# A change to a kernel

A Trainium2 kernel in raw Bass. Each change is traced through the code before it is run; then its result is given, and at the end why.

## The inputs

From the reference program:

~~~python
kernel_name = 'mk_xattn_ffn_d2_seqx_r4_99bfd0'
~~~

The reference program's inputs, by name, type and shape:

~~~text
x: float32 [8, 256, 256]
ctx_1024: float32 [8, 256, 256]
L0_xattn_in_proj_w: float32 [768, 256]
L0_xattn_in_proj_b: float32 [768]
L0_xattn_out_w: float32 [256, 256]
L0_xattn_out_b: float32 [256]
L0_ffn_router_w: float32 [16, 256]
L0_ffn_gate_up_w: float32 [16, 256, 512]
L0_ffn_down_w: float32 [16, 256, 256]
L0_ffn_shared_gate_w: float32 [512, 256]
L0_ffn_shared_up_w: float32 [512, 256]
L0_ffn_shared_down_w: float32 [256, 512]
L1_xattn_Wq: float32 [256, 256]
L1_xattn_bq: float32 [256]
L1_xattn_Wk: float32 [256, 256]
L1_xattn_bk: float32 [256]
L1_xattn_Wv: float32 [256, 256]
L1_xattn_bv: float32 [256]
L1_xattn_Wo: float32 [256, 256]
L1_xattn_bo: float32 [256]
L1_ffn_W_router: float32 [256, 8]
L1_ffn_b_router: float32 [8]
L1_ffn_W1: float32 [8, 256, 1024]
L1_ffn_b1: float32 [8, 1024]
L1_ffn_W2: float32 [8, 1024, 256]
L1_ffn_b2: float32 [8, 256]
~~~

## The kernel

This version passes the check below. Parts that the changes do not touch are left out, as marked.

~~~python
from contextlib import ExitStack
import concourse.bass as bass
from concourse import mybir
def xattn_moe_program(nc, a, out):
    F32, BF16, F16 = mybir.dt.float32, mybir.dt.bfloat16, mybir.dt.float16
    U32, I32 = mybir.dt.uint32, mybir.dt.int32
    ALU, ACT, AX = mybir.AluOpType, mybir.ActivationFunctionType, mybir.AxisListType
    ds = bass.ds
    P = 128
    N, D = a["x"].shape
    T = N // P
    KD = D // P
    TC = 4
    CW = TC * P
    NC = T // TC
# ... lines 16 to 23 left out
    SCALE = float(HD) ** -0.5
    EPS = 1e-5
    V1 = HD + 1
    KV = [1, 2]
    NE = [16, 8]
    NS = [47, 39]
    QUAD = 4
    SPREAD = [[0, 1, 3, 4, 4], [0, 2, 3, 4, 5, 7, 8]]
    GROUPS = NC
    SH = 512
    SHB = SH // P
    UPW = [512, 1024]
    HK = [2, 8]
    WCOL = [KD * UPW[l] + HK[l] * D for l in range(2)]
    PIECES = 16
    PER = [PIECES // e for e in NE]
    PCOL = [WCOL[l] // PER[l] for l in range(2)]
    WS = 64.0
    HS = [64.0, 1.0]
    PASSES = [(0, 0), (1, 0), (0, 1)]
    assert all(s * P >= 2 * N + (e - 1) * (P - 1) for s, e in zip(NS, NE))
    STEPS = lambda n: [1 << i for i in range((n - 1).bit_length())]
    ctx = ExitStack()
    with ctx:
        def sb(name, shape, dt=F32):
            return ctx.enter_context(nc.sbuf_tensor(name, shape, dt))
        def sem(name):
            return ctx.enter_context(nc.semaphore(name))
        def dram(name, shape, dt):
# ... lines 53 to 59 stand in the diff
        iota_e = consts[:, 3 * P:3 * P + 16]
        iota_c = consts[:, 3 * P + 16:3 * P + 32]
        iota_s = consts[:, 3 * P + 32:3 * P + 32 + 48]
        arena = sb("arena", [P, 38656])
        k_stack, q_stack = (arena[:, w:w + 8192].bitcast(F16).rearrange("p (h t) -> p h t", h=H // 2) for w in (0, 8192))
        k_parts, q_parts = ([arena[:, w + 1024 * u:w + 1024 * (u + 1)].bitcast(F16).rearrange("p (s m t) -> p s m t", s=PARTS, m=KD)
                             for u in range(2)] for w in (16384, 18432))
        arena2, arena3, arena4 = arena[:, 24576:28672], arena[:, 28672:33024], arena[:, 33024:38656]
        xn_all = [[arena[:, w + 1024 * c:w + 1024 * (c + 1)].rearrange("p (t d) -> p t d", t=TC) for c in range(NC)] for w in (16384, 12288)]
        EARLY = (NC - 1) * TC
        early_stats = arena[:, 20992:20992 + 6 * EARLY].rearrange("p (t n) -> p t n", n=6)
        early_mean_var = arena[:, 21088:21088 + 2 * EARLY].rearrange("p (t n) -> p t n", n=2)
        early_var, early_std, early_rstd = (arena[:, 21120 + 16 * i:21120 + 16 * i + EARLY] for i in range(3))
        wts_bytes = arena[:, :].bitcast(mybir.dt.uint8)
        wts = [arena[:, 0:PIECES * PCOL[l]].bitcast(F16).rearrange("p (q c) -> p q c", c=PCOL[l]) for l in range(2)]
        INV_AT = [16896, 8192]
        inv_col = [arena[:, w:w + 2048].bitcast(F16).rearrange("p (i b) -> p i b", b=P) for w in INV_AT]
        inv_one = [arena[:, w + 2048:w + 2048 + T * S].bitcast(F16).rearrange("p (i s) -> p i s", s=S) for w, S in zip(INV_AT, NS)]
        inv_two = [arena[:, w + 2048 + T * S:w + 2048 + 3 * T * S].bitcast(F16).rearrange("p (i v s) -> p i v s", v=2, s=S)
                   for w, S in zip(INV_AT, NS)]
        y_got = [arena[:, w:w + 2 * TC * D].rearrange("p (i t d) -> p i t d", i=2, t=TC) for w in (20480, 22528, 33024, 36608)]
        probs = [arena2[:, 1024 * i:1024 * (i + 1)] for i in range(4)]
        sh_hid = [arena2[:, 2048 * u:2048 * (u + 1)].rearrange("p (m t) -> p m t", m=SHB) for u in range(2)]
        v_all = arena3[:, 0:T * H * V1].rearrange("p (t h c) -> p t h c", t=T, h=H)
        xs = [[arena3[:, 1024 * c + 512 * part:1024 * c + 512 * (part + 1)].bitcast(F16).rearrange("p (k t) -> p k t", k=KD)
               for part in range(2)] for c in range(NC)]
        ctxT = arena2[:, 0:4096].rearrange("p (k t) -> p k t", k=KD)
        bvo = sb("bvo", [P, 2, D])
        att = sb("att", [P, D])
# ... lines 89 to 100 left out
        y_rows = [arena4[:, 4608 + 256 * u:4864 + 256 * u] for u in range(4)]
        RESULTS = [4, 2]
# ... lines 103 to 115 left out
        att_w = sb("att_w", [P, 4, KD, D])
# ... lines 117 to 123 left out
        up_home = sb("up_home", [P, 2, KD, D])
# ... lines 125 to 129 left out
        bqk_raw, bqk = sb("bqk_raw", [P, 2, KD]), sb("bqk", [P, 2, KD])
        far = arena4[0:16, 3072:3584].bitcast(F16)
        stats = sb("stats", [P, TC, 6])
        mean_var = sb("mean_var", [P, TC, 2])
        var_eps, std, rstd = (sb(n, [P, TC]) for n in ("var_eps", "std", "rstd"))
        neg_max = [sb(f"neg_max{u}", [P, H]) for u in range(2)]
        neg_maxT = sb("neg_maxT", [H, P], F16)
        att_raw = arena[:, 20480:20992]
        inv_den = sb("inv_den", [P, H, 1])
        logits = sb("logits", [P, T, 16])
        top = sb("top", [P, T, 8])
        top_i = sb("top_i", [P, T, 8], U32)
        idx_f = sb("idx_f", [P, 2, T, 1])
        scratch = [arena[:, 16896:19456], arena[:, 14336:16384]]
        hots = [[scratch[l][:, T * NE[l] * i:T * NE[l] * (i + 1)] for i in range(6)] for l in range(2)]
        over2 = [scratch[l][:, T * NE[l] * 6:(T * 6 + 16) * NE[l]].rearrange("p (e c) -> p e c", c=16) for l in range(2)]
        tiles_e, end0, end1, base = (sb(n, [P, 16]) for n in ("tiles_e", "end0", "end1", "base"))
        slot_f = sb("slot_f", [P, 2, T])
        slot = sb("slot", [P, 2, T], I32)
        le2 = [scratch[l][:, (T * 6 + 16) * NE[l]:(T * 6 + 16 + NS[l]) * NE[l]].rearrange("p (s e) -> p s e", e=NE[l]) for l in range(2)]
        exp_f = sb("exp_f", [P, 48])
        expert = sb("expert", [P, 48], I32)
        packed_f = sb("packed_f", [P, 48])
        packed = sb("packed", [P, 48], I32)
        gates = sb("gates", [P, T, 2])
        gap = sb("gap", [P, T])
        iota_b, pcol = sb("iota_b", [P, P], F16), sb("pcol", [P, 1])
        minus = sb("minus", [P, P], F16)
        inv_val = sb("inv_val", [P, 2 * T, 2], F16)
# ... lines 159 to 164 stand in the diff
        bank = ctx.enter_context(nc.psum_tensor("bank", [P, 8, 512], F32))
        trT = bank[:, 0:2]
        kP, vP, qP = bank[:, 2:4], bank[:, 4:6], bank[:, 6:8]
        mx = [bank[:, 0], bank[:, 1]]
        sc = [bank[:, 2:4], bank[:, 4:6]]
        attP, misc = bank[:, 6], bank[:, 7]
        spare = bank[:, 4]
        rP = [bank[:, 6], bank[:, 7]]
        trR = bank[:, 4:6]
        posP, cntP = bank[:, 4], bank[:, 5]
        invP, gateP = cntP, posP
        sgP, suP = [bank[:, 0], bank[:, 1]], [bank[:, 2], bank[:, 3]]
        sdP = bank[:, 6:8]
        lowP = [bank[:, 0:2], bank[:, 2:4]]
        upP = [bank[:, 2 * u:2 * u + 2] for u in range(2)]
        yP = [bank[:, 4 + u, 0:D] for u in range(2)]
        rowsTP = [bank[:, 6 + u, 0:D] for u in range(2)]
        once = {n: sem(n) for n in ("consts_in", "ones_set", "far_set", "far_in", "w_in", "wqk_in", "wqk_ready", "gates_ready", "cnt_mm", "iota_ready", "bias_step", "sum_in")}
        x_in = [sem(f"x_in{c}") for c in range(min(NC, 2))]
        def block_sems(l):
            names = """var_ready sd_ready xn_ready bo_added k_mm v_mm tr_mm q_mm k_hi xT_ready q_hi
                kparts_ready qparts_ready v_ready chunk_step
                max_mm max_read nmt_mm nm_ready shift_in sc_mm exp_done pv_mm raw_ready ott_mm norm_step
                norm_done at_mm atT_ready op_mm x_att
                r_mm lg_ready xn_kept
                step routed
                w_hi w_lo xt_mm rows_hi rowsT_ready up_mm hid_a hidT_ready dn_mm y_ready x_ffn""".split()
            s = {n: sem(f"{n}_{l}") for n in names}
# ... lines 193 to 200 left out
            for n in ("rows_in",) + (("b1_in", "b2_in") if l else ("gathered",)):
                s[n] = [sem(f"{n}{u}_{l}") for u in range(2)]
            s["y_stored"] = [sem(f"y_stored{u}_{l}") for u in range(RESULTS[l])]
            return s
        B = [block_sems(l) for l in range(2)]
# ... lines 206 to 218 left out
        def after(eng, s, count):
            if not (isinstance(count, int) and count <= 0):
                eng.wait_ge(s, count)
# ... lines 222 to 270 left out
        def load_piece0(queue, q):
            first, e = KD * UPW[0], ORDER[0][q]
            queue.dma_start(staged[0][q][:, 0:first].rearrange("p (k n) -> p k n", k=KD),
                            a["exp_up0"][e].rearrange("(k p) n -> p k n", p=P)).then_inc(B[0]["w_staged"][q % 3], 16)
            queue.dma_start(staged[0][q][:, first:WCOL[0]].rearrange("p (k n) -> p k n", k=HK[0]),
                            a["exp_dn0"][e].rearrange("(k p) n -> p k n", p=P)).then_inc(B[0]["w_staged"][q % 3], 16)
        W_IN, WQK_IN = 5 * 16, 3 * 16
        def load_attention_weights(queue, l):
            s = B[l]
            w = a[f"att_w{l}"].rearrange("(q p) n -> p q n", p=P)
            queue.dma_start(att_w[:, 0:2].rearrange("p w k n -> p (w k) n"), w[:, 0:2 * KD]).then_inc(once["wqk_in"], 16)
            for g in range(2):
                queue.dma_start(bqk_raw[64 * g:64 * g + 64].rearrange("p b m -> p (b m)"),
                                a[f"bqk{l}"][64 * g:64 * g + 64].rearrange("(s r) c -> r s c", s=4)).then_inc(once["wqk_in"], 16)
            queue.dma_start(att_w[:, 2:4].rearrange("p w k n -> p (w k) n"), w[:, 2 * KD:4 * KD]).then_inc(once["w_in"], 16)
            for i in range(2):
                queue.dma_start(bvo[:, i], a[f"bvo{l}"][i:i + 1, :].to_broadcast([P, D])).then_inc(once["w_in"], 16)
            queue.dma_start(router_w[:, :, 0:NE[l]],
                            a[f"router_w{l}"].rearrange("(k p) e -> p k e", p=P)).then_inc(once["w_in"], 16)
            queue.dma_start(router_b[:, 0:NE[l]], a[f"router_b{l}"].to_broadcast([P, NE[l]])).then_inc(once["w_in"], 16)
        COUNTED, INVERTED = [2, 4], [3, 5]
        GATED = 6
        by_token = lambda x, c: x.rearrange("(t p) d -> p t d", p=P)[:, c * TC:(c + 1) * TC]
        block = ctx.enter_context(nc.Block())
        @block.sync
        def _(sp):
            def project(l):
                s = B[l]
                sp.wait_ge(once["far_set"], l + 1)
# ... lines 300 to 306 stand in the diff
                else:
                    for c in range(NC - 1):
                        keys(0, c)
                        queries(0, c)
                        if c == 0:
                            for raw, name in ((sh_gate, "sh_gate"), (sh_up, "sh_up")):
                                sp.dma_start(raw, a[name].rearrange("(k p) n -> p k n", p=P)).then_inc(sh["w_in"], 16)
            def keys(l, c):
                s = B[l]
                sp.wait_ge(s["kparts_ready"], c + 1)
                stack(sp, k_stack, k_parts[c % 2], c, 1, s["k_in"][c % 2])
            def queries(l, c):
                s = B[l]
                sp.wait_ge(s["qparts_ready"], c + 1)
                stack(sp, q_stack, q_parts[c % 2], c, 0, s["q_in"][c % 2])
            def attend(l):
                s = B[l]
                if l == 0:
                    for i in range(T):
                        place_shift(sp, 0, i)
                        if i == 1:
                            keys(0, NC - 1)
                        if i == 2:
                            queries(0, NC - 1)
                        if i == 5:
                            sp.wait_ge(s["q_mm"], NC)
                            sp.wait_ge(sh["w_in"], 2 * 16)
                            sp.dma_start(sh_down, a["sh_down"].rearrange("(k p) n -> p k n", p=P)).then_inc(sh["w_in"], 16)
                        if 6 <= i < 9:
# ... lines 336 to 362 left out
                s = B[1]
                if STAGE1[q] == "p8":
                    stacked(sp, s["k_in"], NC - 1)
                    stacked(sp, s["q_in"], NC - 1)
                if STAGE1[q] in ("p14", "p15"):
                    sp.wait_ge(s["pv_mm"], 2 * T)
                if STAGE1[q] == "t":
                    sp.wait_ge(s["r_mm"], NC)
                if STAGE1[q] == "w":
                    sp.wait_ge(s["op_mm"], T)
                if STAGE1[q] in STAGE1[:q]:
                    low_done(sp, max(e for e in range(q) if STAGE1[e] == STAGE1[q]))
                if LANDED1[q] != "ahead" and LANDED1[q] in LANDED1[:q]:
                    sp.wait_ge(s["w_staged"][LANDED1[q]], 16 * LANDED1[:q].count(LANDED1[q]))
                r = ORDER[1][q]
                w, k = (a["exp_up1"], KD) if r % 2 == 0 else (a["exp_dn1"], HK[1])
                sp.dma_start(staged[1][q].rearrange("p (k n) -> p k n", k=k),
                             w[r // 2].rearrange("(k p) n -> p k n", p=P)).then_inc(s["w_staged"][LANDED1[q]], 16)
            def load_biases():
                s, S = B[1], NS[1]
                sp.wait_ge(s["routed"], 3)
                def step(i, u):
                    e = sp.value_load(expert[0:1, ds(i, 1)], min_val=0, max_val=NE[1] - 1)
                    after(sp, s["hid_a"], (i - 1) * 2)
                    sp.dma_start(b1_col[u], a["exp_b1"][ds(e, 1)].rearrange("o p k -> p (o k)")).then_inc(s["b1_in"][u], 16)
                    after(sp, s["y_ready"], i - 1)
                    sp.dma_start(b2_row[u], a["exp_b2"][ds(e, 1)].to_broadcast([P, D])).then_inc(s["b2_in"][u], 16)
                in_all_pairs(sp, S, step)
            def load_context(l, lo, hi):
# ... lines 392 to 402 stand in the diff
            load_context(0, 0, 1)
            load_x(0)
            sp.dma_start(consts[:], a["consts"]).then_inc(once["consts_in"], 16)
            load_context(0, 1, NC)
            for c in range(1, NC):
                load_x(c)
            for l in range(2):
                project(l)
                attend(l)
                if l == 0:
                    load_weights0()
                    sp.wait_ge(sh["gu_mm"], NC * SHB * 2)
# ... lines 415 to 421 stand in the diff
                    load_biases()
            for u in range(2):
                sp.wait_ge(B[1]["y_stored"][u], (NS[1] + 1 - u) // 2 * 16)
        @block.tensor
        def _(pe):
            mm, tr = nc.tensor.matmul, nc.tensor.transpose
            def keep_running(to, n, cols):
                for _ in range(n):
                    mm(to[:, 0:cols], ident, consts[:, 0:cols], start=True, stop=True)
            def project(l):
                s = B[l]
                wq, wk = wqk[l][:, 0], wqk[l][:, 1]
                pe.wait_ge(once["wqk_ready"], (l + 1) * 2)
                def keys(c):
                    if l:
                        pe.wait_ge(s["ctx_in"][0], NC * 16)
                    else:
                        pe.wait_ge(s["ctx_in"][min(c, 1)], 16 if c == 0 else (NC - 1) * 16)
                    after(pe, s["kparts_ready"], c)
                    for m in range(KD):
                        for k in range(KD):
                            last = mm(kP[:, m], wk[:, k, m * P:(m + 1) * P], ctxT[:, k, c * CW:(c + 1) * CW], start=k == 0, stop=k == KD - 1)
                    last.then_inc(s["k_mm"], 1)
                def turn_tokens(c, u):
                    if l == 0 and c == NC - 1:
                        pe.wait_ge(s["xT_ready"], c)
                        keep_running(trT[:, 0], 3, 3 * P)
                    pe.wait_ge(s["xn_ready"], c + 1)
                    after(pe, s["xT_ready"], c)
# ... lines 451 to 454 left out
                def values(c):
                    after(pe, s["v_ready"], c)
                    for t in range(TC):
                        for k in range(KD):
                            last = mm(vP[:, t // 2, (t % 2) * D:(t % 2 + 1) * D], ctxT[:, k, c * CW + t * P:c * CW + (t + 1) * P], wv[:, k],
# ... lines 460 to 470 left out
                def output_bias():
# ... lines 472 to 476 left out
                    for k in range(KD):
                        last = mm(bank[:, 6, 0:D], att[:, k * P:(k + 1) * P], wo[:, k], start=k == 0, stop=k == KD - 1)
                    last.then_inc(once["bias_step"], 1)
                if l == 0:
# ... lines 481 to 484 left out
                    pe.wait_ge(once["iota_ready"], 2)
# ... lines 486 to 500 left out
                else:
                    keys(0)
                    output_bias()
                    pe.wait_ge(B[0]["y_ready"], NS[0])
# ... lines 505 to 546 left out
            def attend(l):
# ... lines 548 to 611 left out
                def project_out(i):
                    pe.wait_ge(s["atT_ready"], i + 1)
                    for k in range(KD):
                        last = mm(misc[:, 0:D], attT[:, k], wo[:, k], start=k == 0, stop=k == KD - 1)
# ... lines 616 to 696 left out
            def invert(l):
                s, S = B[l], NS[l]
# ... lines 699 to 728 left out
            def shared_down(c, u):
# ... lines 730 to 734 left out
                for t in range(TC):
                    for k in range(SHB):
                        last = mm(sdP[:, t // 2, (t % 2) * D:(t % 2 + 1) * D], sh_hid[u][:, k, t * P:(t + 1) * P], sh_down[:, k],
                                  start=k == 0, stop=k == SHB - 1)
                last.then_inc(sh["d_mm"], 1)
            def experts(l):
                s, S = B[l], NS[l]
# ... lines 742 to 762 left out
                def find_second(e, k):
                    for part in range(2):
                        pe.lower_ap(wts_bytes[:, ds(e + place_of(1, part, k * D), 2 * D)].bitcast(F16))
# ... lines 766 to 802 left out
                def may_finish(i):
                    after(pe, s["y_ready"], i - 1)
                    pe.wait_ge(s["hidT_ready"], (i + 1) * (4 if l else 2))
                def second_product(e, u, n):
                    k, (w, x) = n // len(PASSES), PASSES[n % len(PASSES)]
                    last = mm(yP[u], hidT[u][x][:, k], weights(e, 1, w, k * D, D), start=n == 0, stop=n == n_second - 1)
                    if n == n_second - 1:
                        last.then_inc(s["dn_mm"], 1)
# ... lines 811 to 879 left out
        def _(act):
# ... lines 881 to 887 left out
            def project(l):
# ... lines 889 to 916 left out
                def output_bias():
                    act.wait_ge(once["bias_step"], l * 5 + 1)
                    fn(att[:], bank[:, 7, 0:D], ACT.Copy).then_inc(once["bias_step"], 1)
# ... lines 920 to 961 left out
            def attend(l):
# ... lines 963 to 987 left out
                def copy_attention(i):
                    act.wait_ge(s["at_mm"], i + 1)
                    after(act, s["op_mm"], i)
                    fn(attT[:].rearrange("p k t -> p (k t)"), misc[:, 0:D], ACT.Copy).then_inc(s["atT_ready"], 1)
# ... lines 992 to 1093 left out
            def experts0():
                s, S = B[0], NS[0]
# ... lines 1096 to 1102 left out
                def gate(i, u):
                    act.wait_ge(s["up_mm"], 2 * i + 1)
                    after(act, s["hid_v"], i - 1)
                    fn(gate_act[u], upP[u][:, 0, 0:D], ACT.Silu, scale=1 / WS).then_inc(s["hid_a"], 1)
# ... lines 1107 to 1110 left out
            def experts1():
                s, S = B[1], NS[1]
# ... lines 1113 to 1140 left out
        def _(dve):
# ... lines 1142 to 1144 left out
            def normalise(l, c, u, chain, n, free):
# ... lines 1146 to 1151 left out
                v.tensor_scalar(var_eps[:], mean_var[:, :, 1], EPS, None, ALU.add).then_inc(B[l]["var_ready"], 1)
# ... lines 1153 to 1155 left out
                for t in range(TC):
                    last = v.tensor_scalar(xn[u][:, t], x_res[:, ds(c * TC + t, 1)].rearrange("p o d -> p (o d)"),
                                           mean_var[:, t, 0:1], rstd[:, t:t + 1], ALU.subtract, ALU.mult)
                last.then_inc(B[l]["xn_ready"], 1)
            def project(l):
                s = B[l]
                def cut_rest(parts, f, bias, s_ready):
                    for m in range(KD):
                        last = v.scalar_tensor_tensor(out=parts[:, 1, m], in0=f[:, m], scalar=bias[:, m:m + 1], in1=parts[:, 0, m],
                                                      op0=ALU.add, op1=ALU.subtract)
# ... lines 1166 to 1182 left out
                def output_bias():
                    dve.wait_ge(once["bias_step"], l * 5 + 3)
                    v.tensor_tensor(bvo[:, 1], bank[:, 6, 0:D], bvo[:, 1], ALU.add).then_inc(once["bias_step"], 1)
# ... lines 1186 to 1224 left out
            def keep_first(l):
                dve.wait_ge(B[l]["nmt_mm"], 1)
                v.tensor_scalar(neg_maxT[:], mx[0][0:H, 0:P], 1 / SHIFT, None, ALU.mult).then_inc(B[l]["nm_ready"], 1)
            def attend(l):
# ... lines 1229 to 1238 left out
                def keep_maxima(i):
                    dve.wait_ge(s["nmt_mm"], i + 1)
                    after(dve, s["shift_in"], i * 2 * 16)
                    v.tensor_scalar(neg_maxT[:], misc[0:H, 0:P], 1 / SHIFT, None, ALU.mult).then_inc(s["nm_ready"], 1)
                def divide(i):
# ... lines 1244 to 1248 left out
                    v.tensor_tensor(att[:].rearrange("p (h d) -> p h d", h=H), sums[:, :, 0:HD],
                                    inv_den[:].to_broadcast([P, H, HD]), ALU.mult).then_inc(s["norm_done"], 1)
                def add(i):
                    dve.wait_ge(s["op_mm"], i + 1)
                    x = x_res[:, ds(i, 1)].rearrange("p o d -> p (o d)")
                    v.tensor_tensor(x, misc[:, 0:D], x, ALU.add).then_inc(s["x_att"], 1)
                chain = routing[l]
                def step(i, u):
# ... lines 1257 to 1267 left out
                    if not first:
                        add(i - 1)
# ... lines 1270 to 1279 left out
                    if left == 1:
# ... lines 1281 to 1285 left out
                        v.tensor_scalar(early_var, early_mean_var[:, :, 1], EPS, None, ALU.add).then_inc(s["var_ready"], 1)
# ... lines 1287 to 1299 left out
                def apply(c, of, r):
                    for t in range(TC):
                        last = v.tensor_scalar(xn_all[l][c][:, t], x_res[:, c * TC + t], of[:, t, 0:1], r[:, t:t + 1], ALU.subtract, ALU.mult)
# ... lines 1303 to 1305 left out
                add(T - 1)
# ... lines 1307 to 1313 left out
                v.tensor_scalar(var_eps[:], mean_var[:, :, 1], EPS, None, ALU.add).then_inc(s["var_ready"], 1)
# ... lines 1315 to 1317 left out
            def route(l):
                s, E = B[l], NE[l]
                chain = routing[l]
                def step(c, u):
# ... lines 1322 to 1329 left out
                    v.tensor_tensor(logits[:, ds(c * TC, TC), 0:E], rP[u][:, 0:TC * E].rearrange("p (t e) -> p t e", t=TC),
                                    router_b[:, 0:E].rearrange("p (o e) -> p o e", o=1).to_broadcast([P, TC, E]),
                                    ALU.add).then_inc(s["lg_ready"], 1)
# ... lines 1333 to 1340 left out
            def dispatch(l):
                s, E, S = B[l], NE[l], NS[l]
# ... lines 1343 to 1358 left out
                v.tensor_tensor(h1, over_t(iota_e[:, 0:E]), idx_f[:, 0].to_broadcast([P, T, E]), ALU.is_equal)
                chain.then(v.tensor_tensor(h2, over_t(iota_e[:, 0:E]), idx_f[:, 1].to_broadcast([P, T, E]), ALU.is_equal))
                v.tensor_tensor(ha, h1, h2, ALU.add).then_inc(s["routed"], 1)
# ... lines 1362 to 1370 left out
                for d in STEPS(T):
                    v.tensor_copy(dst[:, 0:d], src[:, 0:d])
                    chain.then(v.tensor_tensor(dst[:, d:T], src[:, d:T], src[:, 0:T - d], ALU.add))
# ... lines 1374 to 1379 left out
                chain.then(v.reduce_sum(tiles_e[:, 0:E], over[:, 0:E], axis=AX.X))
                src, dst = tiles_e, end0
                for d in STEPS(E):
                    v.tensor_copy(dst[:, 0:d], src[:, 0:d])
                    chain.then(v.tensor_tensor(dst[:, d:E], src[:, d:E], src[:, 0:E - d], ALU.add))
# ... lines 1385 to 1388 left out
                chain.then(v.tensor_tensor(le[:, 0:S, 0:E], end[:, 0:E].rearrange("p (o e) -> p o e", o=1).to_broadcast([P, S, E]),
                                           iota_s[:, 0:S].rearrange("p (s o) -> p s o", o=1).to_broadcast([P, S, E]), ALU.is_le))
                chain.then(v.reduce_sum(exp_f[:, 0:S], le[:, 0:S, 0:E], axis=AX.X))
                chain.then(v.tensor_scalar(exp_f[:, 0:S], exp_f[:, 0:S], float(E - 1), None, ALU.min))
                v.tensor_copy(expert[:, 0:S], exp_f[:, 0:S])
                chain.then(v.tensor_copy(packed_f[:, 0:S], exp_f[:, 0:S]))
                for k in range(1, QUAD + 2):
                    chain.then(v.scalar_tensor_tensor(out=packed_f[:, 0:S - k], in0=exp_f[:, k:S], scalar=float(E ** k),
                                                      in1=packed_f[:, 0:S - k], op0=ALU.mult, op1=ALU.add))
# ... lines 1398 to 1405 left out
                chain.then(v.tensor_scalar(base[:, 0:E], base[:, 0:E], float(P), None, ALU.mult))
                chain.then(v.tensor_tensor(other, run, cn, ALU.subtract))
                chain.then(v.tensor_tensor(other, other, over_t(base[:, 0:E]), ALU.add))
                chain.then(v.tensor_tensor(other, posP[:, 0:T * E].rearrange("p (t e) -> p t e", t=T), other, ALU.add))
                for i, h in enumerate((h1, h2)):
                    chain.then(v.tensor_tensor(cn, h, other, ALU.mult))
                    chain.then(v.reduce_sum(slot_f[:, i], cn, axis=AX.X))
                v.tensor_copy(slot[:], slot_f[:]).then_inc(s["routed"], 1)
                if l == 1:
# ... lines 1415 to 1418 left out
                    chain.then(v.tensor_scalar(slot_f[:, 0], gap[:], 1.0, None, ALU.add))
                    chain.then(v.reciprocal(gates[:, :, 0], slot_f[:, 0]))
                    chain.then(v.tensor_tensor(gates[:, :, 1], gates[:, :, 0], gap[:], ALU.mult))
# ... lines 1422 to 1428 left out
                    v.reduce_sum(slot_gate[:, 0:S], gateP[:, 0:2 * S].rearrange("p (v s) -> p s v", v=2), axis=AX.X).then_inc(s["routed"], 1)
            def inverse_values(l, values):
                n, S = 2 * T, NS[l]
                return v.tensor_tensor(inv_two[l], inv_one[l].rearrange("p i (o s) -> p i o s", o=1).to_broadcast([P, n, 2, S]),
                                       values[:].rearrange("p i (v o) -> p i v o", o=1).to_broadcast([P, n, 2, S]), ALU.mult)
            def inverse(l):
                s, chain, n, S = B[l], own[l], 2 * T, NS[l]
                dve.wait_ge(s["routed"], 3)
                flat = slot[:].rearrange("p i t -> p (i t)")
                v.tensor_scalar(tile_col[:, 0], flat, 7, None, ALU.logical_shift_right)
                chain.then(v.tensor_scalar(tile_col[:, 1], flat, P - 1, None, ALU.bitwise_and))
                of_slot = lambda k, m, lo=0, hi=n: tile_col[:, k, lo:hi].rearrange("p (i o) -> p i o", o=1).to_broadcast([P, hi - lo, m])
                def columns(lo, hi):
                    v.tensor_tensor(inv_col[l][:, lo:hi], iota_b[:].rearrange("p (o b) -> p o b", o=1).to_broadcast([P, hi - lo, P]),
                                    of_slot(1, P, lo, hi), ALU.is_equal)
                if l == 0:
                    shared_hidden(2, 0)
                    cut_low(0, 8)
                    cut_low(0, 9)
                    shared_add(1)
                    columns(0, n // 2)
                    shared_hidden(2, 1)
                    columns(n // 2, n)
                    shared_hidden(2, 2)
                    cut_low(0, 10)
                    shared_hidden(2, 3)
                else:
                    columns(0, n)
                chain.then(v.tensor_tensor(inv_one[l], iota_b[:, 0:S].rearrange("p (o s) -> p o s", o=1).to_broadcast([P, n, S]), of_slot(0, S), ALU.is_equal))
                if l == 0:
                    shared_hidden(3, 0)
                inverse_values(l, inv_val).then_inc(s["routed"], 1)
            def inverse_read(l):
# ... lines 1462 to 1468 stand in the diff
                chain.then(v.tensor_tensor(at_f[:, 0:S], at_f[:, 0:S], p_of, ALU.add))
                chain.then(v.tensor_tensor(put_i[:, 0:S], at_f[:, 0:S], pad[0][:, 0:S], ALU.add))
                last = v.tensor_scalar(get_i[:, 0:S], put_i[:, 0:S], N - 1, None, ALU.bitwise_and)
                if l:
                    chain.then(last)
                    last = v.tensor_tensor(put_i[:, 0:S], get_i[:, 0:S], pad[1][:, 0:S], ALU.add)
                last.then_inc(s["routed"], 1)
            def shared_low(w):
                dve.wait_ge(sh["p_hi"], w + 1)
                v.scalar_tensor_tensor(out=sh_parts[w][1], in0=(sh_gate, sh_up)[w], scalar=WS, in1=sh_parts[w][0],
                                       op0=ALU.mult, op1=ALU.subtract).then_inc(sh["p_lo"], 1)
            def tokens_low(c):
                dve.wait_ge(sh["p_hi"], 3 + c)
                v.tensor_tensor(xs[c][1], xnf[c % 2], xs[c][0], ALU.subtract).then_inc(sh["p_lo"], 1)
            def shared_hidden(c, m):
                dve.wait_ge(sh["gu_mm"], (c * SHB + m) * 2 + 2)
                dve.wait_ge(sh["act"], c * SHB + m + 1)
                if m == 0:
                    after(dve, sh["d_mm"], c - 1)
                v.tensor_tensor(sh_hid[c % 2][:, m], suP[m % 2], sh_act[:, (m % 2) * 512:(m % 2 + 1) * 512], ALU.mult).then_inc(sh["hid"], 1)
            def shared_add(c):
                dve.wait_ge(sh["d_mm"], c + 1)
                x = x_res[:, ds(c * TC, TC)].rearrange("p (b t) d -> p b (t d)", b=2)
                v.scalar_tensor_tensor(out=x, in0=sdP, scalar=1 / WS, in1=x, op0=ALU.mult, op1=ALU.add).then_inc(sh["x"], 1)
            def cut_low(l, q):
                s = B[l]
                dve.wait_ge(s["w_hi"], q + 1)
                high, low = (wts[l][:, ds(ORDER[l][q] * 2 + part, 1)].rearrange("p o c -> p (o c)") for part in range(2))
                v.scalar_tensor_tensor(out=low, in0=staged[l][q], scalar=WS, in1=high, op0=ALU.mult, op1=ALU.subtract).then_inc(s["w_lo"], 1)
# ... lines 1498 to 1507 left out
            def keep_result(l, i, w):
                s, u, n = B[l], w % 2, RESULTS[l]
                dve.wait_ge(s["dn_mm"], i + 1)
                after(dve, s["y_stored"][w % n], (i // n) * 16)
                if l == 0:
                    v.tensor_scalar(y_rows[w], yP[u], 1 / (WS * HS[0]), None, ALU.mult).then_inc(s["y_ready"], 1)
                else:
                    dve.wait_ge(s["b2_in"][u], (i // 2 + 1) * 16)
                    v.scalar_tensor_tensor(out=y_rows[u], in0=yP[u], scalar=1 / (WS * HS[1]), in1=b2_row[u],
                                           op0=ALU.mult, op1=ALU.add).then_inc(s["y_step"], 1)
                    dve.wait_ge(s["y_step"], i + 1)
                    v.tensor_scalar(y_rows[u], y_rows[u], slot_gate[:, ds(i, 1)], None, ALU.mult).then_inc(s["y_ready"], 1)
            def experts(l):
                s, S = B[l], NS[l]
                def hidden0(i, u):
# ... lines 1523 to 1525 left out
                    v.scalar_tensor_tensor(out=hid[:, 0:D], in0=upP[u][:, 1, 0:D], scalar=HS[0] / WS, in1=gate_act[u],
                                           op0=ALU.mult, op1=ALU.mult).then_inc(s["hid_v"], 1)
                    dve.wait_ge(s["hid_v"], i + 1)
                    after(dve, s["dn_mm"], i - 1)
                    hidden_parts(0, hid[:, 0:D], [hidT[u][part][:, 0:KD].rearrange("p k t -> p (k t)") for part in range(2)], i)
                def hidden1(i, u):
                    after(dve, s["dn_mm"], i - 1)
                    for half in range(2):
                        dve.wait_ge(s["hid_a"], 2 * i + half + 1)
                        hidden_parts(1, hid[:, half * 512:(half + 1) * 512],
                                     [hidT[u][part][:, half * 4:half * 4 + 4].rearrange("p k t -> p (k t)") for part in range(2)],
                                     2 * i + half)
                hidden = hidden1 if l else hidden0
                def step(i, w):
                    u = w % 2
                    if not (isinstance(i, int) and i + 2 >= S):
                        row_parts(l, i + 2, u)
                    if not (isinstance(i, int) and i < 1):
                        keep_result(l, i - 1, (w - 1) % 4)
                    if not (isinstance(i, int) and i + 1 >= S):
                        hidden(i + 1, 1 - u)
                if l == 0:
                    row_parts(0, 0, 0)
                    row_parts(0, 1, 1)
                hidden(0, 0)
                if l:
                    in_all_pairs(dve, S, step)
                else:
                    in_all_quads(dve, S, step)
                keep_result(l, S - 1, (S - 1) % 4)
            def combine(l, g):
# ... lines 1557 to 1563 stand in the diff
                                                      in1=x_res[:, t], op0=ALU.mult, op1=ALU.add)
                        if i == 1:
                            last.then_inc(s["x_ffn"], 1)
                    if i == 0:
                        chain.then(last)
                dve.wait_ge(s["x_ffn"], (g + 1) * T // GROUPS)
            dve.wait_ge(once["consts_in"], 16)
            v.tensor_scalar(minus[:], ident, -1 / WS, None, ALU.mult)
            dve.wait_ge(once["cnt_mm"], 1)
            v.tensor_copy(iota_b[:], bank[:, 6, 0:P]).then_inc(once["iota_ready"], 1)
            v.tensor_copy(pcol[:], bank[:, 7, 0:1]).then_inc(once["iota_ready"], 1)
# ... lines 1575 to 1581 stand in the diff
                route(l)
                dispatch(l)
                if l == 0:
                    inverse(0)
                    cut_low(0, 11)
                    shared_add(2)
                    cut_low(0, 12)
                    inverse_read(0)
                    shared_hidden(3, 1)
                    cut_low(0, 13)
                    shared_hidden(3, 2)
                    cut_low(0, 14)
                    shared_hidden(3, 3)
                    cut_low(0, 15)
                    shared_add(3)
                else:
                    cut_low(1, 13)
                    cut_low(1, 14)
                    row_parts(1, 0, 0)
                    row_parts(1, 1, 1)
                    cut_low(1, 15)
# ... lines 1603 to 1625 stand in the diff
                    pool.wait_ge(s["xn_ready"], c + 1)
                    x = x_res[:, ds(c * TC, TC)]
                    pool.tensor_tensor(x, x, bvo[:, 1:2].to_broadcast([P, TC, D]), ALU.add).then_inc(s["bo_added"], 1)
                in_pairs(pool, NC, add_bias)
                def keep_sum(c):
                    pool.wait_ge(s["x_att"], (c + 1) * TC)
                    pool.dma_start(by_token(out, c), x_res[:, c * TC:(c + 1) * TC]).then_inc(once["sum_in"], 16)
                if l:
                    for c in range(NC - 1):
                        keep_sum(c)
                for c in range(NC):
                    pool.wait_ge(s["xn_ready"], NC + c + 1)
                    pool.dma_start(by_token(xn_d[l], c), xn_all[l][c]).then_inc(s["xn_kept"], 16)
                if l:
                    keep_sum(NC - 1)
                S = NS[l]
                pool.wait_ge(s["xn_kept"], NC * 16)
                pool.wait_ge(s["routed"], 5)
                if l:
                    pool.wait_ge(once["sum_in"], NC * 16)
                if l == 0:
                    pool.wait_ge(s["w_lo"], 14)
                def get(i):
                    after(pool, s["xt_mm"], i - 1)
                    pool.indirect_dma_start(rows[l][i % 2], None, xn_d[l],
# ... lines 1651 to 1670 stand in the diff
    import concourse.bacc as bacc
    from concourse import mybir as mb
    from concourse.bass_utils import run_bass_kernel_spmd as run
    g = {k: np.asarray(v) for k, v in inputs.items()}
    shape = g["x"].shape
    d = shape[-1]
    p = 128
    c = np.zeros((p, 3 * p + 32 + 48), np.float32)
    c[:, 0:p] = np.eye(p)
    c[:, p:2 * p] = np.arange(p)[:, None] < np.arange(p)[None, :]
    c[:, 2 * p:3 * p] = 1
    c[:, 3 * p:3 * p + 16] = np.arange(16)
    c[:, 3 * p + 16:3 * p + 32] = p * np.arange(16)
    c[:, 3 * p + 32:] = np.arange(48)
    cols = lambda b: b.reshape(2, p).T
    w0, b0 = g["L0_xattn_in_proj_w"], g["L0_xattn_in_proj_b"]
    arrays = {
        "ones_row": np.full((1, 16384), 0x3F803F80, np.uint32).view(np.float32),
        "x": g["x"].reshape(-1, d), "ctxT": g["ctx_1024"].reshape(-1, d).T, "consts": c,
        "att_w0": np.concatenate([w0[0:d].T, w0[d:2 * d].T, w0[2 * d:].T, g["L0_xattn_out_w"].T]),
        "att_w1": np.concatenate([g[f"L1_xattn_W{n}"].T for n in "qkvo"]),
        "bqk0": np.concatenate([cols(b0[0:d]), cols(b0[d:2 * d])], 1),
        "bqk1": np.concatenate([cols(g["L1_xattn_bq"]), cols(g["L1_xattn_bk"])], 1),
        "bvo0": np.stack([b0[2 * d:], g["L0_xattn_out_b"]]), "bvo1": np.stack([g["L1_xattn_bv"], g["L1_xattn_bo"]]),
        "router_w0": g["L0_ffn_router_w"].T, "router_w1": g["L1_ffn_W_router"],
        "router_b0": np.zeros((1, 16), np.float32), "router_b1": g["L1_ffn_b_router"][None],
        "sh_gate": g["L0_ffn_shared_gate_w"].T, "sh_up": g["L0_ffn_shared_up_w"].T, "sh_down": g["L0_ffn_shared_down_w"].T,
        "exp_up0": g["L0_ffn_gate_up_w"], "exp_dn0": g["L0_ffn_down_w"],
        "exp_up1": g["L1_ffn_W1"], "exp_dn1": g["L1_ffn_W2"],
# ... lines 1700 to 1708 left out
~~~

## The check

Each version is built for the chip and then run in the instruction-level simulator with its race detector on. The run must end, and the outputs must be finite and agree with the reference within bounds. A version can fail by a data race, a semaphore race, a deadlock, NaN or inf, wrong values, a read of memory that it has not written, or a refusal by the build. The simulator fills memory that was never written with NaN and refuses most reads of bytes that still belong to an earlier tile.

## Change 1, to the kernel above

~~~diff
--- before.py
+++ after.py
@@ -53,7 +53,7 @@
             return nc.dram_tensor(name, shape, dt, kind="Internal").ap()
         TOKENS = 48 * P
         xn_d = [dram(f"xn_d{l}", (N, D), F32) for l in range(2)]
-        y_d = dram("y_d", (NS[0] * P, D), F32)
+        y_d = dram("y_d", (TOKENS + 2 * N, D), F32)
         x_res = sb("x_res", [P, T, D])
         consts = sb("consts", list(a["consts"].shape))
         ident, ltri, ones = consts[:, 0:P], consts[:, P:2 * P], consts[:, 2 * P:3 * P]
@@ -159,6 +159,7 @@
         gate_two = sb("gate_two", [P, 2 * T, 2], F16)
         tile_col = sb("tile_col", [P, 2, 2 * T], I32)
         pad = [sb(f"pad{l}", [P, 48]) for l in range(2)]
+        own_row = sb("own_row", [P, 48])
         at_f = sb("at_f", [P, 48])
         get_i, put_i = sb("get_i", [P, 48], I32), sb("put_i", [P, 48], I32)
         slot_gate = sb("slot_gate", [P, 48])
@@ -300,7 +301,13 @@
                 for g in range(2):
                     sp.dma_start(k_stack[64 * g + KR:64 * g + KR + 1].rearrange("o h t -> o (h t)"), far).then_inc(once["far_in"], 16)
                 if l:
+                    for u in range(RESULTS[0]):
+                        sp.wait_ge(B[0]["y_stored"][u], (NS[0] + RESULTS[0] - 1 - u) // RESULTS[0] * 16)
+                    load_results(0)
+                    load_results(1)
                     keys(1, 0)
+                    load_results(2)
+                    load_results(3)
                     keys(1, 1)
                     queries(1, 0)
                     queries(1, 1)
@@ -392,11 +399,11 @@
                 for c in range(lo, hi):
                     sp.dma_start(ctxT[:, :, ds(c * CW, CW)],
                                  a["ctxT"].rearrange("(k p) t -> p k t", p=P)[:, :, ds(c * CW, CW)]).then_inc(B[l]["ctx_in"][0 if l else min(c, 1)], 16)
-            def store_results():
+            def load_results(c):
                 s = B[0]
-                for i in range(NS[0]):
-                    sp.wait_ge(s["y_ready"], i + 1)
-                    sp.dma_start(y_d[i * P:(i + 1) * P], y_rows[i % 4]).then_inc(s["y_stored"][i % 4], 16)
+                after(sp, s["gathered"][c % 2], c // 2 * 2 * 16)
+                for i in range(2):
+                    sp.dma_start(y_got[c][:, i], by_token(y_d[TOKENS + i * N:TOKENS + (i + 1) * N], c)).then_inc(s["gathered"][c % 2], 16)
             def load_x(c):
                 of_chunk = slice(c * TC, (c + 1) * TC)
                 sp.dma_start(x_res[:, of_chunk], a["x"].rearrange("(t p) d -> p t d", p=P)[:, of_chunk]).then_inc(x_in[min(c, 1)], 16)
@@ -415,7 +422,6 @@
                     load_attention_weights(sp, 1)
                     sp.wait_ge(sh["d_mm"], NC)
                     load_context(1, 0, NC)
-                    store_results()
                 else:
                     for q in (7, 6, 8, 9, 10, 11, 12, 13, 14, 15):
                         load_weights1(q)
@@ -1462,7 +1468,7 @@
                 s, chain, S = B[l], own[l], NS[l]
                 dve.wait_ge(once["cnt_mm"], INVERTED[l])
                 p_of, tile_of = invP[:, 0:S], invP[:, S:2 * S]
-                v.tensor_scalar(pad[0][:, 0:S], tile_of, 0.0, pcol[:], ALU.is_equal, ALU.mult)
+                v.scalar_tensor_tensor(out=pad[0][:, 0:S], in0=tile_of, scalar=0.0, in1=own_row[:, 0:S], op0=ALU.is_equal, op1=ALU.mult)
                 if l:
                     v.tensor_scalar(pad[1][:, 0:S], tile_of, 0.0, float(N), ALU.is_equal, ALU.mult)
                 chain.then(v.tensor_scalar(at_f[:, 0:S], tile_of, float(P), None, ALU.mult))
@@ -1557,7 +1563,7 @@
                 s = B[l]
                 chain = own[l]
                 dve.wait_ge(once["gates_ready"], l + 1)
-                dve.wait_ge(s["gathered"][g % 2], (g // 2 + 1) * 2 * TC * 16)
+                dve.wait_ge(s["gathered"][g % 2], (g // 2 + 1) * 2 * 16)
                 for i in range(2):
                     for t in range(g * T // GROUPS, (g + 1) * T // GROUPS):
                         last = v.scalar_tensor_tensor(out=x_res[:, t], in0=y_got[g][:, i, t - g * TC], scalar=gates[:, t, i:i + 1],
@@ -1575,7 +1581,8 @@
             dve.wait_ge(once["iota_ready"], 2)
             v.tensor_copy(inv_val[:, :, 0], pcol[:].to_broadcast([P, 2 * T])).then_inc(once["iota_ready"], 1)
             v.tensor_copy(inv_val[:, :, 1], iota_b[:, TOKENS // P:TOKENS // P + 2 * T]).then_inc(once["iota_ready"], 1)
-            dve.wait_ge(once["iota_ready"], 4)
+            v.tensor_scalar(own_row[:], iota_s, float(P), pcol[:], ALU.mult, ALU.add).then_inc(once["iota_ready"], 1)
+            dve.wait_ge(once["iota_ready"], 5)
             for l in range(2):
                 project(l)
                 attend(l)
@@ -1603,23 +1610,11 @@
                 experts(l)
         @block.gpsimd
         def _(pool):
-            def gather_results():
-                s = B[0]
-                for u in range(RESULTS[0]):
-                    pool.wait_ge(s["y_stored"][u], (NS[0] + RESULTS[0] - 1 - u) // RESULTS[0] * 16)
-                for c in range(NC):
-                    after(pool, s["gathered"][c % 2], c // 2 * 2 * TC * 16)
-                    for i in range(2):
-                        for t in range(TC):
-                            pool.indirect_dma_start(y_got[c][:, i, t], None, y_d, bass.IndirectOffsetOnAxis(
-                                ap=slot[:, i, c * TC + t:c * TC + t + 1], axis=0)).then_inc(s["gathered"][c % 2], 16)
             pool.memset(far, SHIFT).then_inc(once["far_set"], 1)
             for l in range(2):
                 s = B[l]
                 if l == 0:
                     pool.memset(v_all[:, :, :, HD:V1].rearrange("p t h o -> p (t h) o"), 1.0).then_inc(once["ones_set"], 1)
-                if l:
-                    gather_results()
                 pool.wait_ge(once["bias_step"], l * 5 + 4)
                 pool.wait_ge(s["qparts_ready"], NC)
                 def add_bias(c, u):
@@ -1651,20 +1646,23 @@
                                             bass.IndirectOffsetOnAxis(ap=get_i[:, i:i + 1], axis=0)).then_inc(s["rows_in"][i % 2], 16)
                 def put(i):
                     pool.wait_ge(s["y_ready"], i + 1)
+                    if l == 0:
+                        pool.indirect_dma_start(y_d, bass.IndirectOffsetOnAxis(ap=put_i[:, i:i + 1], axis=0),
+                                                y_rows[i % 4], None).then_inc(s["y_stored"][i % 4], 16)
+                        return
                     after(pool, s["y_stored"][1 - i % 2], (i + 1) // 2 * 16)
                     pool.indirect_dma_start(out, bass.IndirectOffsetOnAxis(ap=put_i[:, i:i + 1], axis=0),
                                             y_rows[i % 2], None, bounds_check=N - 1, oob_is_err=False, compute_op=ALU.add).then_inc(s["y_stored"][i % 2], 16)
                 BEHIND = 5
-                for i in range(S + BEHIND if l else S):
+                for i in range(S + BEHIND):
                     if i < S:
                         get(i)
-                    if l and i >= BEHIND:
+                    if i >= BEHIND:
                         put(i - BEHIND)
                     if l == 0 and i == BEHIND:
                         pool.wait_ge(sh["hid"], NC * SHB)
                         pool.memset(v_all[:, :, :, HD:V1].rearrange("p t h o -> p (t h) o"), 1.0).then_inc(once["ones_set"], 1)
                 if l == 0:
-                    pool.wait_ge(s["dn_mm"], S)
                     pool.memset(far, SHIFT).then_inc(once["far_set"], 1)
 def kernel(**inputs):
     import numpy as np
~~~

### Trace

1. The hunks, in order.
 - `y_d` grows from `NS[0] * P` rows to `TOKENS + 2 * N`.
 - New SBUF tensor `own_row` [P, 48], fp32.
 - SP `project(1)` gains waits on the four `y_stored` semaphores of layer 0 and four `load_results` calls.
 - `store_results` becomes `load_results(c)`: two plain DMAs from `y_d` to `y_got[c]`, on `gathered[c % 2]`.
 - The `store_results()` call goes.
 - `pad[0]` is now made from `own_row`, in place of `pcol`.
 - `combine` waits for `* 2 * 16`, in place of `* 2 * TC * 16`.
 - DVE writes `own_row`; its `iota_ready` wait rises to 5.
 - Pool loses `gather_results`.
 - `put` gains a layer 0 scatter by `put_i` from `y_rows[i % 4]`; the loop runs S + 5 trips for both layers; the `dn_mm` wait before the `far` memset goes.

2. Sizes. TC = 4, and `y_got` holds 2·TC·D = 2048 columns, so D = 256 and KD = 2. The assert requires 47·128 = 6016 >= 2N + 15·127, so N is at most 2055. Regions such as `xn_all`, with four chunks of 1024 columns from 12288 to 16384, agree with NC = 4, T = 16, N = 2048. TOKENS = 6144, so `y_d` has 10240 rows. `TOKENS` is assigned two lines above its use.

3. Which row does a filled slot name? `inv_val[:, :, 0]` is p, and `inv_val[:, :, 1]` is `iota_b[:, 48:80]`, so pair index j = 16i + t carries 48 + j. Then `at_f` = (48 + 16i + t)·128 + p = 6144 + 2048i + 128t + p. The read side takes `y_d[TOKENS + i * N:TOKENS + (i + 1) * N]` through `by_token`, row (4c + t)·128 + p. For c = 3, t = 3, i = 1, p = 127 both give 10239. All 4096 rows read are named by one filled slot each, because every token and choice owns a slot.

4. Which row does an empty slot name? There `tile_of` and `p_of` are 0, so `put_i` is `own_row` = 128·s + p, at most 46·128 + 127 = 6015. That is below 6144 and unique over s and p. With the old `pcol` value, different tiles would have shared rows; now no two writes meet. `get_i = put_i & 2047` stays in `xn_d`; 6144 is 3·2048, so filled slots still yield their token. Layer 1 has `put_i = get_i + N` for empties, still past `bounds_check=N - 1`.

5. Scatters of layer 0 can be in flight together; is that a race in DRAM? The Trainium skill (DMA page) says nothing orders DMAs across the engines, and that indices within one DMA must be unique. By steps 3 and 4 the rows are disjoint within and between DMAs, and no accumulate is used, so no bytes are shared. A detector that took the whole of `y_d` for each scatter would object; nothing printed shows that it does. This remains a small risk.

6. `own_row`: `v.tensor_scalar(own_row[:], iota_s, float(P), pcol[:], ALU.mult, ALU.add)`. `iota_s` is loaded under `consts_in`; `pcol` is complete after the wait for 2. An immediate with a pointer scalar is legal. Increments are 1, 2 (iota_b, pcol), 3, 4 (inv_val), 5 (own_row), so the wait for 5 covers all. The printed PE wait is for 2, met by the first two; any wait in left-out lines is met by DVE increments in the same order as before. Values up to 6143 are exact in fp32. The tensor adds 192 bytes per partition; the full SBUF sum cannot be formed.

7. The new `pad[0]` instruction has in0 in PSUM (`invP`) and in1 in SBUF. The Trainium skill's PSUM page allows one PSUM tensor input, so two-PSUM reads as zeros do not arise. (tile == 0)·own_row is the value wanted. `pad[0]` is read behind `chain.then` of the later `at_f` writes.

8. Is `put_i` visible to Pool? It is written inside `chain.then`, then `get_i` carries the increment of `routed`; Pool waits for `routed` 5 before the loop. When is it overwritten? In `inverse_read(1)`, after DVE passes `combine`, which waits for `gathered`, issued by SP after all `y_stored`. That order is transitive.

9. Can the pool loop deadlock? Trip i runs `get(i)`, then `put(i - 5)` waiting for `y_ready` >= i - 4.
 - First: `get(0..5)`, then `put(0)` needs `keep_result(0)`, in DVE `step(1)`, after `row_parts(3)`, which needs only tile 3. `keep_result(0..3)` wait for 0 on `y_stored`.
 - Middle: DVE `step(20)` does `row_parts(22)`, then `keep_result(19)`, waiting for `y_stored[3]` >= 64, the fourth store there, `put(15)`. That is issued in trip 20, before `get(21)` and thus before tile 22 existed. For `get(22)` Pool must pass `put(16)`, needing `keep_result(16)` of `step(17)`. No cycle.
 - Last: trips 47 to 51 only put 42 to 46; `put(46)` needs `y_ready` 47 from the trailing `keep_result(46)`, which waits for `put(42)`, issued in trip 47.
 - At i = 5 the wait for `sh["hid"]` 16 follows `put(0)`; `shared_hidden` lies before `experts(0)` on DVE, so it is already met.

10. Can one `y_stored` count mix two DMAs? `put(i + 4)` follows `keep_result(i + 4)`, which waited for `put(i)` in full. One in flight per semaphore, as the skill's warning about shared DMA semaphores asks.

11. The `far` memset covers arena columns 36096 to 36608. The removed wait was `dn_mm` >= 47. `put(46)` waits for `y_ready` 47, and `keep_result(46)` waited for `dn_mm` 47, so the order is kept. `y_rows` start at 33024 + 4608 = 37632, so the last scatter's source is not overwritten.

12. SP in `project(1)`: `far_set` 2 guards the rows written into `k_stack` over `wts[0]`. Then the waits are (47 + 3 - u)//4·16: 12, 12, 12, 11 stores, totalling 47. `y_got[0]` and `y_got[1]` (20480 to 24576) overlie `wts[0]`, finished with `dn_mm`. `y_got[3]` (36608 to 38656) overlies all four `y_rows`; this is dangerous if a scatter is still reading them, but the `y_stored` waits precede every load.

13. `gathered` counts: chunks 0 and 2 use semaphore 0, and `load_results(2)` waits for 32 first; `combine` waits for 32, 32, 64, 64. Each load posts 2·16. These match.

14. Could `keys(1, 0)` before `load_results(2)` close a cycle? It needs `kparts_ready` 1. PE runs `keys(0)` before waiting for `y_ready`, but the DVE order of layer 1 `project` is left out; only a `combine` of chunk 2 or 3 ahead of the first K parts would hang. No printed line shows that.

15. Weighing: rows are exact and disjoint, counts agree and the removed waits are implied by others. The riskiest access is the load into `y_got[3]` over `y_rows`, closed by the four `y_stored` waits on SP. The remaining doubts are the left-out DVE order and the treatment of overlapping indirect writes. The forecast is a pass.

Verdict before the run: it passes the check (chance of passing: 80 in 100).

### Result

The version passed the check. It also gave the right result on a Trainium2 chip.

## Why change 1 passed

A near version failed with a data race:

~~~text
RaceCondition: Single-core race (core 0)
WRITE(y_d) without proper synchronization with prior op WRITE(y_d) that updates y_stored0_0 to 32, but this WRITE only waited on y_stored0_0 >= 16. Both are SDMA packets (numbered per (queue, engine) ring, over the whole run, in the order their producers registered them): prior is packet #18 on SWDGE queue 0 (qPoolDynamic) engine 4; current is packet #22 on SWDGE queue 0 (qPoolDynamic) engine 4: same ring (engine 4), but no packet from #18 up to (not including) #22 carries DMB or WB, and a bit on the later packet itself orders nothing before it. Remedy: DMB or WB on the earlier packet (or one  [cut]
[cut]
~~~

From that version to this one:

~~~diff
--- before.py
+++ after.py
@@ -160,4 +160,5 @@
         tile_col = sb("tile_col", [P, 2, 2 * T], I32)
         pad = [sb(f"pad{l}", [P, 48]) for l in range(2)]
+        own_row = sb("own_row", [P, 48])
         at_f = sb("at_f", [P, 48])
         get_i, put_i = sb("get_i", [P, 48], I32), sb("put_i", [P, 48], I32)
@@ -1468,5 +1469,5 @@
                 dve.wait_ge(once["cnt_mm"], INVERTED[l])
                 p_of, tile_of = invP[:, 0:S], invP[:, S:2 * S]
-                v.tensor_scalar(pad[0][:, 0:S], tile_of, 0.0, pcol[:], ALU.is_equal, ALU.mult)
+                v.scalar_tensor_tensor(out=pad[0][:, 0:S], in0=tile_of, scalar=0.0, in1=own_row[:, 0:S], op0=ALU.is_equal, op1=ALU.mult)
                 if l:
                     v.tensor_scalar(pad[1][:, 0:S], tile_of, 0.0, float(N), ALU.is_equal, ALU.mult)
@@ -1581,5 +1582,6 @@
             v.tensor_copy(inv_val[:, :, 0], pcol[:].to_broadcast([P, 2 * T])).then_inc(once["iota_ready"], 1)
             v.tensor_copy(inv_val[:, :, 1], iota_b[:, TOKENS // P:TOKENS // P + 2 * T]).then_inc(once["iota_ready"], 1)
-            dve.wait_ge(once["iota_ready"], 4)
+            v.tensor_scalar(own_row[:], iota_s, float(P), pcol[:], ALU.mult, ALU.add).then_inc(once["iota_ready"], 1)
+            dve.wait_ge(once["iota_ready"], 5)
             for l in range(2):
                 project(l)
~~~

The easiest break is in `y_d`. Layer 0 now scatters by `put_i`, and nothing orders one tile's scatter against the next. The code and the message decide the case: two unordered writes must not name the same row. The Trainium skill likewise gives DMAs no order without a completion wait.

Filled slots name 6144 + 2048i + 128t + p, one row per token and choice. Empty slots name `own_row` = 128s + p, at most 6015. All rows are distinct.

In the near version an empty slot took `pcol`, so it named row p whatever its tile. Two tiles with an empty slot at the same p then wrote the same row. The message shows this: a write of `y_d` against the one that takes `y_stored0_0` to 32, which is `put(4)`, while the later write had waited only for 16. The later write is likely `put(5)`, `put(6)` or `put(7)`, since `put(8)` follows a wait for 32. The wait before a `put` protects the `y_rows` buffer, not the rows of `y_d`.

`load_results` reads only from row `TOKENS` up, so the shared rows held values nobody reads. Harm from the near version on a chip is unlikely, but not run. The `y_stored` waits on SP still order the loads after all 47 scatters.

The trace in hindsight. The forecast was right. Steps 3 to 5 decided it, and step 4 even named the near version's fault: "With the old `pcol` value, different tiles would have shared rows". Recounted: 6015 for the last empty slot, 10239 for the last filled one, stores 12 + 12 + 12 + 11 = 47, and `put(15)` behind the wait for 64. The result settles the doubt in step 5: the checker flagged shared rows in the near version and accepted disjoint ones here, so it did not treat each scatter as the whole of `y_d`. It also settles step 14, which rested on the left-out DVE order of layer 1 `project`: no cycle arose. The SBUF sum left open in step 6 fits.

To carry over. When plain stores become indirect scatters that may be in flight together, compute the destination row of padding slots as well as filled ones, and check that no two unordered scatters name the same row, even one that nobody reads.
